# A change to a kernel

A Trainium2 kernel in Tile for eight cores. Each change is traced through the code before it is run; then its result is given, and at the end why.

## The inputs

From the reference program:

~~~python
kernel_name = 'mk_vit_tower_d1_tok_img1024_r4_af52ec'
~~~

The reference program's inputs, by name, type and shape, before any split over the cores:

~~~text
x: bfloat16 [16, 3, 96, 96]
L0_tok_W: bfloat16 [256, 768]
L0_tok_b: bfloat16 [256]
L0_tok_cls_token: bfloat16 [1, 1, 256]
L0_tok_pos_embed: bfloat16 [1, 37, 256]
L0_attn_W_Q: bfloat16 [16, 64, 256]
L0_attn_W_K: bfloat16 [16, 64, 256]
L0_attn_W_V: bfloat16 [16, 64, 256]
L0_attn_W_O: bfloat16 [16, 256, 64]
L0_attn_b_Q: bfloat16 [16, 64]
L0_attn_b_K: bfloat16 [16, 64]
L0_attn_b_V: bfloat16 [16, 64]
L0_attn_b_O: bfloat16 [256]
L0_ffn_W1: bfloat16 [1024, 256]
L0_ffn_b1: bfloat16 [1024]
L0_ffn_W2: bfloat16 [256, 1024]
L0_ffn_b2: bfloat16 [256]
~~~

## The kernel

This version passes the check below.

~~~python
import numpy as np
import ml_dtypes
import concourse.bass as bass
import concourse.tile as tile
from concourse import mybir
from concourse.libnrt import (
    PhysicalAddress,
    get_dma_mask_from_physical,
    logical_to_physical_core_id,
)
F32 = mybir.dt.float32
BF16 = mybir.dt.bfloat16
ALU = mybir.AluOpType
ACTF = mybir.ActivationFunctionType
AX = mybir.AxisListType
NEG = -1.0e30
LN_EPS = 1e-5
Q_EPS = 1e-5
def input_shard_spec():
    return {"x": (("core_a", "core_b", "hbm"), None, None, None)}
def _consts():
    c = np.zeros((128, 680), np.float32)
    c[:, 0:128] = np.eye(128)
    c[0:64, 128:192] = 1.0
    c[64:128, 192:256] = 1.0
    for img in range(2):
        for r in range(37):
            c[r, 256 + 64 * img + r] = 1.0
        c[37, 256 + 64 * img : 256 + 64 * img + 36] = 1.0
        c[38, 256 + 64 * img + 36] = 1.0
    pos = np.array([r + 1 for r in range(36)] + [0])
    m = np.where(pos[None, :] > pos[:, None], NEG, 0.0)
    for h in range(8):
        c[0:37, 384 + 37 * h : 384 + 37 * (h + 1)] = m
    return c
def kernel(tc, ins, outs):
    nc = tc.nc
    out = outs[0]
    x = ins["x"]
    PE = mybir.EngineType.PE
    ctab = nc.inline_tensor(_consts().astype(ml_dtypes.bfloat16), name="ctab")
    from contextlib import ExitStack
    with ExitStack() as st:
        sb = st.enter_context(tc.sbuf_pool(name="sb", bufs=1))
        psH = st.enter_context(tc.psum_pool(name="psH", bufs=1))
        psS = st.enter_context(tc.psum_pool(name="psS", bufs=1))
        psW = st.enter_context(tc.psum_pool(name="psW", bufs=5))
        nc.scalar.preload_act_table_set("natural_log_exp_and_others")
        cst = sb.tile([128, 680], BF16, name="cst")
        nc.scalar.dma_start(out=cst[:], in_=ctab[:, :])
        ident = cst[:, 0:128]
        bones = cst[:, 128:256]
        esel = cst[0:39, 256:384]
        mask = cst[0:37, 384:680]
        wt_nat = sb.tile([128, 2, 768], BF16, name="wt_nat")
        nc.sync.dma_start(out=wt_nat[:], in_=ins["L0_tok_W"][:, :].rearrange("(a p) d -> p a d", p=128))
        x2 = sb.tile([128, 36, 96], BF16, name="x2")
        xv = x[:, :, :, :].rearrange("b c (ph py) w -> py (b c ph) w", py=16)
        for s in range(8):
            eng = (nc.scalar, nc.gpsimd)[s % 2]
            n = 96 - 2 * s
            eng.dma_start(out=x2[s : 128 : 8, :, 0:n], in_=xv[:, :, 2 * s : 96])
        posb = sb.tile([39, 256], BF16, name="posb")
        pe_ = ins["L0_tok_pos_embed"]
        nc.gpsimd.dma_start(out=posb[0:36, :], in_=pe_[0, 1:37, :])
        nc.gpsimd.dma_start(out=posb[36:37, :], in_=pe_[0, 0:1, :])
        nc.gpsimd.dma_start(out=posb[37:38, :], in_=ins["L0_tok_b"][:].unsqueeze(0))
        nc.gpsimd.dma_start(out=posb[38:39, :], in_=ins["L0_tok_cls_token"][0, 0:1, :])
        rows = sb.tile([1, 4, 1024], BF16, name="rows")
        nc.gpsimd.dma_start(out=rows[:, 0, :], in_=ins["L0_attn_b_Q"][:, :].flatten().unsqueeze(0))
        nc.gpsimd.dma_start(out=rows[:, 1, :], in_=ins["L0_attn_b_K"][:, :].flatten().unsqueeze(0))
        nc.gpsimd.dma_start(out=rows[:, 2, :], in_=ins["L0_attn_b_V"][:, :].flatten().unsqueeze(0))
        nc.gpsimd.dma_start(out=rows[:, 3, :], in_=ins["L0_ffn_b1"][:].unsqueeze(0))
        orow = sb.tile([1, 2, 256], BF16, name="orow")
        nc.gpsimd.dma_start(out=orow[:, 0, :], in_=ins["L0_attn_b_O"][:].unsqueeze(0))
        nc.gpsimd.dma_start(out=orow[:, 1, :], in_=ins["L0_ffn_b2"][:].unsqueeze(0))
        wo_nat = sb.tile([128, 2, 16, 64], BF16, name="wo_nat")
        for a in range(2):
            nc.scalar.dma_start(
                out=wo_nat[:, a], in_=ins["L0_attn_W_O"][:, a * 128 : (a + 1) * 128, :].rearrange("i d h -> d i h")
            )
        wT = {}
        for nm in ("Q", "K", "V"):
            wT[nm] = sb.tile([128, 2, 1024], BF16, name=f"w{nm}T")
            nc.sync.dma_start_transpose(out=wT[nm][:], in_=ins[f"L0_attn_W_{nm}"][:, :, :].rearrange("i h m -> (i h) m"))
        w1T = sb.tile([128, 2, 1024], BF16, name="w1T")
        nc.sync.dma_start_transpose(out=w1T[:], in_=ins["L0_ffn_W1"][:, :])
        w2T = sb.tile([128, 8, 256], BF16, name="w2T")
        nc.sync.dma_start_transpose(out=w2T[:], in_=ins["L0_ffn_W2"][:, :])
        ones = sb.tile([128, 128], BF16, name="ones")
        nc.gpsimd.memset(ones[:], 1.0)
        onesf = sb.tile([128, 128], F32, name="onesf")
        nc.gpsimd.memset(onesf[:], 1.0)
        vblk = sb.tile([128, 2, 8, 128], BF16, name="vblk")
        nc.gpsimd.memset(vblk[:], 0.0)
        amat = sb.tile([128, 8, 2, 64], BF16, name="amat")
        nc.gpsimd.memset(amat[:], 0.0)
        zT = sb.tile([128, 8, 2, 64], BF16, name="zT")
        nc.gpsimd.memset(zT[:], 0.0)
        h1T = sb.tile([128, 8, 2, 64], BF16, name="h1T")
        nc.gpsimd.memset(h1T[:], 0.0)
        dummy = sb.tile([128, 1], F32, name="dummy")
        epst = sb.tile([128, 1], F32, name="epst")
        nc.vector.memset(epst[:], LN_EPS)
        gath = sb.tile([128, 8, 256], BF16, name="gath")
        nc.vector.memset(gath[:], 0.0)
        wtT = sb.tile([128, 6, 256], BF16, name="wtT")
        for a in range(2):
            pt = psW.tile([128, 6, 128], BF16, name="pw")
            wv = wt_nat[:, a, :].rearrange("p (c ps j) -> p c j ps", c=3, j=2)
            for cj in range(6):
                nc.tensor.transpose(pt[:, cj, :], wv[:, cj // 2, cj % 2, :], ident)
            (nc.vector.tensor_copy if a == 0 else nc.scalar.copy)(
                out=wtT[:, :, a * 128 : (a + 1) * 128], in_=pt[:]
            )
        H = psH.tile([128, 256], F32, name="H")
        mm = nc.tensor.matmul
        mm(H[:], lhsT=esel, rhs=posb[:], start=True, stop=False, skip_group_check=True)
        for cj in range(6):
            for b in range(2):
                xs = x2[:, b * 18 + (cj // 2) * 6 : b * 18 + (cj // 2) * 6 + 6, :].rearrange(
                    "p ph (pw px) -> p (ph pw) px", px=16
                )[:, :, cj % 2]
                mm(H[64 * b : 64 * b + 36, :], lhsT=xs, rhs=wtT[:, cj, :], start=False, stop=True, skip_group_check=True)
        def layernorm_T(tag):
            stt = sb.tile([128, 6], F32, name=f"st{tag}")
            nc.vector.bn_stats(out=stt[:], in_=H[:])
            mv = sb.tile([128, 2], F32, name=f"mv{tag}")
            nc.vector.bn_aggr(out=mv[:], in_=stt[:])
            rstd = sb.tile([128, 1], F32, name=f"rs{tag}")
            nc.scalar.activation(rstd[:], mv[:, 1:2], ACTF.Ln, bias=epst[:])
            nc.scalar.activation(rstd[:], rstd[:], ACTF.Exp, scale=-0.5)
            xn = sb.tile([128, 256], BF16, name=f"xn{tag}")
            nc.vector.tensor_scalar(
                out=xn[:], in0=H[:], scalar1=mv[:, 0:1], scalar2=rstd[:], op0=ALU.subtract, op1=ALU.mult
            )
            pt = psW.tile([128, 2, 128], BF16, name="pw")
            for k in range(2):
                nc.tensor.transpose(pt[:, k, :], xn[:, k * 128 : (k + 1) * 128], ident)
            xnT = sb.tile([128, 2, 2, 64], BF16, name=f"xnT{tag}")
            nc.vector.tensor_copy(out=xnT[:].rearrange("p k b t -> p k (b t)"), in_=pt[:])
            return xnT
        xnT = layernorm_T("a")
        qk = {}
        for n, nm in enumerate(("Q", "K")):
            qk[nm] = sb.tile([128, 8, 2, 37], BF16, name=f"{nm}T")
            for g in range(2):
                pt = psW.tile([128, 4, 2, 37], F32, name="pw")
                for c in range(4):
                    cc = g * 4 + c
                    sl = slice(cc * 128, (cc + 1) * 128)
                    mm(pt[:, c], lhsT=rows[:, n, sl], rhs=ones[0:1, 0:74], start=True, stop=False)
                    for k in range(2):
                        mm(pt[:, c], lhsT=wT[nm][:, k, sl], rhs=xnT[:, k, :, 0:37], start=False, stop=k == 1)
                (nc.vector.tensor_copy if g == 0 else nc.scalar.copy)(out=qk[nm][:, g * 4 : g * 4 + 4], in_=pt[:])
        S = []
        for par in range(2):
            s = psS.tile([128, 8, 37], F32, name=f"S{par}")
            mm(s[:].rearrange("p c q -> p (c q)"), lhsT=esel[0:37, :], rhs=mask, start=True, stop=False, skip_group_check=True)
            S.append(s)
        for c in range(8):
            for par in range(2):
                ps = slice(64 * par, 64 * par + 64)
                for b in range(2):
                    mm(
                        S[par][64 * b : 64 * b + 37, c, :], lhsT=qk["Q"][ps, c, b, :], rhs=qk["K"][ps, c, b, :],
                        start=False, stop=True, skip_group_check=True,
                    )
        for b in range(2):
            pt = psW.tile([128, 8, 64], F32, name="pw")
            for par in range(2):
                ps = slice(64 * par, 64 * par + 64)
                bv = rows[:, 2, :].rearrange("o (c r h) -> o r c h", r=2, h=64)[:, par]
                mm(pt[ps], lhsT=ones[0:1, 0:64], rhs=bv, start=True, stop=False, skip_group_check=True)
                for k in range(2):
                    wv = wT["V"][:, k, :].rearrange("p (c r h) -> p r c h", r=2, h=64)[:, par]
                    mm(pt[ps], lhsT=xnT[:, k, b, :], rhs=wv, start=False, stop=k == 1, skip_group_check=True)
            for par in range(2):
                ps = slice(64 * par, 64 * par + 64)
                (nc.vector.tensor_copy if par == 0 else nc.scalar.copy)(
                    out=vblk[ps, b, :, 64 * par : 64 * par + 64], in_=pt[ps]
                )
        woT = sb.tile([128, 8, 256], BF16, name="woT")
        for a in range(2):
            pt = psW.tile([128, 8, 128], BF16, name="pw")
            for c in range(8):
                nc.tensor.transpose(pt[:, c, :], wo_nat[:, a, 2 * c : 2 * c + 2, :].rearrange("p i h -> p (i h)"), ident)
            (nc.vector.tensor_copy if a == 0 else nc.scalar.copy)(out=woT[:, :, a * 128 : (a + 1) * 128], in_=pt[:])
        q1 = sb.tile([128, 2, 1024], BF16, name="q1")
        q2 = sb.tile([128, 8, 256], BF16, name="q2")
        for i, (w, q) in enumerate(((w1T, q1), (w2T, q2))):
            wf = w[:].rearrange("p a b -> p (a b)")
            qf = q[:].rearrange("p a b -> p (a b)")
            asum = sb.tile([128, 1], F32, name=f"as{i}")
            scr = sb.tile([128, 2048], BF16, name=f"scr{i}")
            nc.scalar.activation(scr[:], wf, ACTF.Abs, accum_out=asum[:])
            tot = psW.tile([128, 1], F32, name="pw")
            mm(tot[:], lhsT=onesf[:], rhs=asum[:], start=True, stop=True)
            thr = sb.tile([128, 2], F32, name=f"thr{i}")
            nc.vector.tensor_scalar(out=thr[:, 0:1], in0=tot[:], scalar1=0.5 / 262144.0, scalar2=0.5 * Q_EPS, op0=ALU.mult, op1=ALU.add)
            nc.vector.tensor_scalar(out=thr[:, 1:2], in0=tot[:], scalar1=-0.5 / 262144.0, scalar2=-0.5 * Q_EPS, op0=ALU.mult, op1=ALU.add)
            lo = sb.tile([128, 2048], BF16, name=f"lo{i}")
            nc.vector.tensor_scalar(out=lo[:], in0=wf, scalar1=thr[:, 1:2], scalar2=None, op0=ALU.is_lt)
            nc.vector.scalar_tensor_tensor(out=qf, in0=wf, scalar=thr[:, 0:1], in1=lo[:], op0=ALU.is_gt, op1=ALU.subtract)
        for par in range(2):
            mx = sb.tile([128, 8], F32, name=f"mx{par}")
            nc.vector.tensor_reduce(out=mx[:], in_=S[par][:], axis=AX.X, op=ALU.max)
            sd = sb.tile([128, 8, 37], F32, name=f"sd{par}")
            nc.vector.tensor_tensor(
                out=sd[:], in0=S[par][:], in1=mx[:].unsqueeze(2).broadcast_to([128, 8, 37]), op=ALU.subtract
            )
            nc.scalar.activation(amat[:, :, par, 0:37], sd[:], ACTF.Exp, scale=0.125)
        pt = psW.tile([128, 8, 2, 64], BF16, name="pw")
        for c in range(8):
            nc.tensor.transpose(
                pt[:, c].rearrange("p b t -> p (b t)"), amat[:, c].rearrange("p r q -> p (r q)"), ident
            )
        AT = sb.tile([128, 8, 2, 37], BF16, name="AT")
        nc.vector.tensor_copy(out=AT[:, 0:4], in_=pt[:, 0:4, :, 0:37])
        nc.scalar.copy(out=AT[:, 4:8], in_=pt[:, 4:8, :, 0:37])
        for g in range(2):
            cs = slice(g * 4, g * 4 + 4)
            den = psW.tile([128, 4, 2, 37], F32, name="pw")
            mm(den[:].rearrange("p c b t -> p (c b t)"), lhsT=bones, rhs=AT[:, cs].rearrange("p c b t -> p (c b t)"), start=True, stop=True)
            zp = psW.tile([128, 4, 2, 37], F32, name="pw")
            for c in range(4):
                for b in range(2):
                    mm(zp[:, c, b, :], lhsT=vblk[:, b, g * 4 + c, :], rhs=AT[:, g * 4 + c, b, :], start=True, stop=True)
            rden = sb.tile([128, 4, 2, 37], F32, name=f"rden{g}")
            nc.vector.reciprocal(out=rden[:], in_=den[:])
            nc.vector.tensor_tensor(out=zT[:, cs, :, 0:37], in0=zp[:], in1=rden[:], op=ALU.mult)
        mm(H[:], lhsT=ones[0:1, :], rhs=orow[:, 0, :], start=False, stop=True, skip_group_check=True)
        for c in range(8):
            mm(H[:], lhsT=zT[:, c].rearrange("p b t -> p (b t)"), rhs=woT[:, c, :], start=False, stop=True, skip_group_check=True)
        xnT2 = layernorm_T("b")
        for g in range(2):
            pt = psW.tile([128, 4, 2, 37], F32, name="pw")
            for c in range(4):
                cc = g * 4 + c
                sl = slice(cc * 128, (cc + 1) * 128)
                mm(pt[:, c], lhsT=rows[:, 3, sl], rhs=ones[0:1, 0:74], start=True, stop=False)
                for k in range(2):
                    mm(pt[:, c], lhsT=q1[:, k, sl], rhs=xnT2[:, k, :, 0:37], start=False, stop=k == 1)
            dst = h1T[:, g * 4 : g * 4 + 4, :, 0:37]
            if g == 0:
                nc.vector.tensor_scalar(out=dst, in0=pt[:], scalar1=0.0, scalar2=None, op0=ALU.max)
            else:
                nc.scalar.activation(dst, pt[:], ACTF.Relu)
        mm(H[:], lhsT=ones[0:1, :], rhs=orow[:, 1, :], start=False, stop=True, skip_group_check=True)
        for c in range(8):
            mm(H[:], lhsT=h1T[:, c].rearrange("p b t -> p (b t)"), rhs=q2[:, c, :], start=False, stop=True, skip_group_check=True)
        fin = sb.tile([128, 256], BF16, name="fin")
        nc.vector.tensor_copy(out=fin[:], in_=H[:])
        with tc.collective(replica_groups=[list(range(8))], shared_outs=[gath[:]], sems=1) as cc:
            (recv,) = cc.sems
            for arm in tc.SwitchCoreId([mybir.EngineType.Pool]):
                rank = arm.logical % 8
                dst = logical_to_physical_core_id(arm.logical - rank, arm.node_id_4, trn_type="TRN2")
                pa = PhysicalAddress.from_phys(dst)
                mask_e = get_dma_mask_from_physical(arm.pa.phys, dst)
                cc.remote_dma(
                    out_ap=gath[:, rank, :], in_ap=fin[:], remote_sem=recv, local_sem=None,
                    pid=pa.pnc, routing_id=pa.rid, dma_engine_mask=mask_e,
                )
                if rank == 0:
                    total = 0
                    for r in range(8):
                        src = logical_to_physical_core_id(arm.logical + r, arm.node_id_4, trn_type="TRN2")
                        total += bin(get_dma_mask_from_physical(src, dst)).count("1")
                    cc.wait_inc(recv, total, acquire=[gath[:]])
        for b in range(2):
            eng = nc.sync if b == 0 else nc.scalar
            ov = out.rearrange("(r b) t e -> b t r e", b=2)
            eng.dma_start(out=ov[b, 1:37], in_=gath[64 * b : 64 * b + 36])
            eng.dma_start(out=ov[b, 0:1], in_=gath[64 * b + 36 : 64 * b + 37])
~~~

## The check

Each version is built for the chip and then run in the instruction-level simulator with its race detector on. The run must end, and the outputs must be finite and agree with the reference within bounds. A version can fail by a data race, a semaphore race, a deadlock, NaN or inf, wrong values, a read of memory that it has not written, or a refusal by the build. The simulator fills memory that was never written with NaN and refuses most reads of bytes that still belong to an earlier tile. Tile gives a tile its slot at its first write; tiles of one tag take their slots in the order in which the code first writes them, while other ready work may be reordered; a deadlock over slots is found when the kernel is built. The race detector takes semaphore waits and drains, with what follows from them, as order. Queue order serves between TensorE's matmuls and transposes, except in the row-tile case below; on another engine it does not order a compute instruction's write after an earlier compute instruction's read, whatever the distance. It also counts as data races, when nothing orders them, two engines on one PSUM bank and 32-partition quadrant, reads included; two matmuls from different row tiles of one tiling mode into one bank and quadrant; and two Pool instructions in which different Q7 cores both read or both write the same 16 partitions, the cores being counted from each operand's start partition. A wait on an engine's compute instruction covers its earlier compute instructions. Most reads of SBUF or PSUM bytes last written under another tensor's name are refused, padding included.

## Change 1, to the kernel above

~~~diff
--- before.py
+++ after.py
@@ -10,248 +10,364 @@
 )
 F32 = mybir.dt.float32
 BF16 = mybir.dt.bfloat16
+U16 = mybir.dt.uint16
 ALU = mybir.AluOpType
 ACTF = mybir.ActivationFunctionType
 AX = mybir.AxisListType
 NEG = -1.0e30
 LN_EPS = 1e-5
 Q_EPS = 1e-5
+T = 37
+R = 74
+MAGIC = 192.0
 def input_shard_spec():
     return {"x": (("core_a", "core_b", "hbm"), None, None, None)}
 def _consts():
-    c = np.zeros((128, 680), np.float32)
-    c[:, 0:128] = np.eye(128)
-    c[0:64, 128:192] = 1.0
-    c[64:128, 192:256] = 1.0
-    for img in range(2):
-        for r in range(37):
-            c[r, 256 + 64 * img + r] = 1.0
-        c[37, 256 + 64 * img : 256 + 64 * img + 36] = 1.0
-        c[38, 256 + 64 * img + 36] = 1.0
-    pos = np.array([r + 1 for r in range(36)] + [0])
-    m = np.where(pos[None, :] > pos[:, None], NEG, 0.0)
-    for h in range(8):
-        c[0:37, 384 + 37 * h : 384 + 37 * (h + 1)] = m
-    return c
+    a = np.zeros((128, 202), np.float32)
+    a[:, 0:128] = np.eye(128)
+    for b in range(2):
+        for t in range(T):
+            m = 128 + b * T + t
+            a[t, m] = 1.0
+            a[37 if t else 38, m] = 1.0
+    c = np.zeros((128, 293), np.float32)
+    c[0:64, 0:64] = 1.0
+    c[64:128, 64:128] = 1.0
+    for b in range(2):
+        c[np.arange(T), 128 + 64 * b + np.arange(T)] = 1.0
+    c[0:T, 256:293] = np.where(np.arange(T)[None, :] > np.arange(T)[:, None], NEG, 0.0)
+    return a, c
 def kernel(tc, ins, outs):
     nc = tc.nc
     out = outs[0]
     x = ins["x"]
-    PE = mybir.EngineType.PE
-    ctab = nc.inline_tensor(_consts().astype(ml_dtypes.bfloat16), name="ctab")
+    E = mybir.EngineType
+    ca, cb = _consts()
+    ctab_a = nc.inline_tensor(ca.astype(ml_dtypes.bfloat16), name="ctab_a")
+    ctab_b = nc.inline_tensor(cb.astype(ml_dtypes.bfloat16), name="ctab_b")
     from contextlib import ExitStack
     with ExitStack() as st:
         sb = st.enter_context(tc.sbuf_pool(name="sb", bufs=1))
         psH = st.enter_context(tc.psum_pool(name="psH", bufs=1))
-        psS = st.enter_context(tc.psum_pool(name="psS", bufs=1))
-        psW = st.enter_context(tc.psum_pool(name="psW", bufs=5))
+        psS = st.enter_context(tc.psum_pool(name="psS", bufs=2))
+        psW = st.enter_context(tc.psum_pool(name="psW", bufs=3))
+        st.enter_context(tc.manual_schedule(engines={E.PE, E.DVE, E.Activation, E.Pool, E.SP}))
+        mm = nc.tensor.matmul
+        vec, act, pool = nc.vector, nc.scalar, nc.gpsimd
+        def wbank(shape, dt, name="pw"):
+            return psW.tile(shape, dt, name=name)
+        dum = sb.tile([128, 512], BF16, name="dum")
+        vec.memset(dum[:], 0.0)
+        posb = sb.tile([128, 256], BF16, name="posb")
+        vec.memset(posb[:], 0.0)
+        brow = sb.tile([128, 128], BF16, name="brow")
+        vec.memset(brow[:], 0.0)
+        x2 = sb.tile([128, 1184], BF16, name="x2")
+        vec.memset(x2[32:64, :], 0.0)
+        for b in range(2):
+            vec.memset(x2[0:32, b * 592 : b * 592 + 16], 0.0)
+        wt_nat = sb.tile([128, 1792], BF16, name="wt_nat")
+        vec.memset(wt_nat[:, 1536:1792], 0.0)
+        epst = sb.tile([128, 1], F32, name="epst")
+        vec.memset(epst[:], LN_EPS)
+        cst = sb.tile([128, 202], BF16, name="cst")
+        act.dma_start(out=cst[:], in_=ctab_a[:, :])
+        ident = cst[:, 0:128]
+        esel = cst[:, 128:202]
+        for a in range(2):
+            nc.sync.dma_start(
+                out=wt_nat[:, a * 768 : a * 768 + 768], in_=ins["L0_tok_W"][a * 128 : a * 128 + 128, :]
+            )
+        def load_x(eng, b, c):
+            eng.dma_start(
+                out=x2[16 * c : 16 * c + 16, b * 592 + 16 : b * 592 + 592].rearrange("p (h w) -> p h w", w=96),
+                in_=x[b, c, :, :].rearrange("(ph py) w -> py ph w", py=16),
+            )
+        load_x(act, 0, 0)
+        load_x(act, 1, 0)
+        load_x(act, 0, 1)
+        load_x(pool, 1, 1)
+        load_x(pool, 0, 2)
+        load_x(pool, 1, 2)
         nc.scalar.preload_act_table_set("natural_log_exp_and_others")
-        cst = sb.tile([128, 680], BF16, name="cst")
-        nc.scalar.dma_start(out=cst[:], in_=ctab[:, :])
-        ident = cst[:, 0:128]
-        bones = cst[:, 128:256]
-        esel = cst[0:39, 256:384]
-        mask = cst[0:37, 384:680]
-        wt_nat = sb.tile([128, 2, 768], BF16, name="wt_nat")
-        nc.sync.dma_start(out=wt_nat[:], in_=ins["L0_tok_W"][:, :].rearrange("(a p) d -> p a d", p=128))
-        x2 = sb.tile([128, 36, 96], BF16, name="x2")
-        xv = x[:, :, :, :].rearrange("b c (ph py) w -> py (b c ph) w", py=16)
-        for s in range(8):
-            eng = (nc.scalar, nc.gpsimd)[s % 2]
-            n = 96 - 2 * s
-            eng.dma_start(out=x2[s : 128 : 8, :, 0:n], in_=xv[:, :, 2 * s : 96])
-        posb = sb.tile([39, 256], BF16, name="posb")
-        pe_ = ins["L0_tok_pos_embed"]
-        nc.gpsimd.dma_start(out=posb[0:36, :], in_=pe_[0, 1:37, :])
-        nc.gpsimd.dma_start(out=posb[36:37, :], in_=pe_[0, 0:1, :])
-        nc.gpsimd.dma_start(out=posb[37:38, :], in_=ins["L0_tok_b"][:].unsqueeze(0))
-        nc.gpsimd.dma_start(out=posb[38:39, :], in_=ins["L0_tok_cls_token"][0, 0:1, :])
-        rows = sb.tile([1, 4, 1024], BF16, name="rows")
-        nc.gpsimd.dma_start(out=rows[:, 0, :], in_=ins["L0_attn_b_Q"][:, :].flatten().unsqueeze(0))
-        nc.gpsimd.dma_start(out=rows[:, 1, :], in_=ins["L0_attn_b_K"][:, :].flatten().unsqueeze(0))
-        nc.gpsimd.dma_start(out=rows[:, 2, :], in_=ins["L0_attn_b_V"][:, :].flatten().unsqueeze(0))
-        nc.gpsimd.dma_start(out=rows[:, 3, :], in_=ins["L0_ffn_b1"][:].unsqueeze(0))
-        orow = sb.tile([1, 2, 256], BF16, name="orow")
-        nc.gpsimd.dma_start(out=orow[:, 0, :], in_=ins["L0_attn_b_O"][:].unsqueeze(0))
-        nc.gpsimd.dma_start(out=orow[:, 1, :], in_=ins["L0_ffn_b2"][:].unsqueeze(0))
-        wo_nat = sb.tile([128, 2, 16, 64], BF16, name="wo_nat")
+        wnat = {}
+        for nm in ("Q", "K", "V"):
+            wnat[nm] = sb.tile([128, 8, 256], BF16, name=f"w{nm}n")
+        w1n = sb.tile([128, 8, 256], BF16, name="w1n")
+        w2n = sb.tile([128, 2, 1024], BF16, name="w2n")
+        wo_n = sb.tile([128, 2, 16, 64], BF16, name="wo_n")
+        wo_p = sb.tile([128, 16, 2, 64], BF16, name="wo_p")
+        def load_w(nm):
+            nc.sync.dma_start(
+                out=wnat[nm][:], in_=ins[f"L0_attn_W_{nm}"][:, :, :].rearrange("i h m -> (i h) m").rearrange("(c p) m -> p c m", p=128)
+            )
+        load_w("Q")
+        load_w("K")
+        pool.dma_start(out=posb[0:37, :], in_=ins["L0_tok_pos_embed"][0, :, :])
+        pool.dma_start(out=posb[37:38, :], in_=ins["L0_tok_b"][:].unsqueeze(0))
+        pool.dma_start(out=posb[38:39, :], in_=ins["L0_tok_cls_token"][0, 0:1, :])
+        bq_v = lambda nm: ins[f"L0_attn_b_{nm}"][:, :].flatten().rearrange("(c p) -> c p", p=128)
+        pool.dma_start(out=brow[0:8, :], in_=bq_v("Q"))
+        pool.dma_start(out=brow[8:16, :], in_=bq_v("K"))
+        cst2 = sb.tile([128, 293], BF16, name="cst2")
+        pool.dma_start(out=cst2[:], in_=ctab_b[:, :])
+        bones = cst2[:, 0:128]
+        msel = cst2[:, 128:256]
+        mask = cst2[:, 256:293]
+        pool.dma_start(out=brow[16:24, :], in_=bq_v("V"))
+        pool.dma_start(out=brow[24:32, :], in_=ins["L0_ffn_b1"][:].rearrange("(c p) -> c p", p=128))
+        pool.dma_start(out=posb[39:40, :], in_=ins["L0_attn_b_O"][:].unsqueeze(0))
+        pool.dma_start(out=posb[40:41, :], in_=ins["L0_ffn_b2"][:].unsqueeze(0))
+        pool.memset(wnat["V"][0:1, 0, 0:2], 0.0)
+        load_w("V")
+        nc.sync.dma_start(out=w1n[:], in_=ins["L0_ffn_W1"][:, :].rearrange("(c p) m -> p c m", p=128))
+        for r in range(2):
+            nc.sync.dma_start(
+                out=wo_n[:, r].rearrange("p l h -> p (l h)"),
+                in_=ins["L0_attn_W_O"][:, :, :].rearrange("(c r) (g l) h -> r c g (l h)", r=2, l=16)[r],
+            )
+        nc.sync.dma_start(out=w2n[:], in_=ins["L0_ffn_W2"][:, :].rearrange("(a p) f -> p a f", p=128))
+        amat = sb.tile([128, 8, 2, 64], BF16, name="amat")
+        pool.memset(amat[:], 0.0)
+        vblk = sb.tile([128, 2, 8, 128], BF16, name="vblk")
+        pool.memset(vblk[:], 0.0)
+        ones = sb.tile([128, 128], BF16, name="ones")
+        pool.memset(ones[:], 1.0)
+        for h in range(2):
+            pool.tensor_copy(out=wo_p[:, 8 * h : 8 * h + 8], in_=wo_n[:, :, 8 * h : 8 * h + 8].rearrange("p r l h -> p l r h"))
+        pd = wbank([128, 512], F32)
+        for _ in range(8):
+            mm(pd[:], lhsT=dum[:, 0:128], rhs=dum[:], start=True, stop=True, skip_group_check=True)
+        wtT = sb.tile([128, 8, 256], BF16, name="wtT")
         for a in range(2):
-            nc.scalar.dma_start(
-                out=wo_nat[:, a], in_=ins["L0_attn_W_O"][:, a * 128 : (a + 1) * 128, :].rearrange("i d h -> d i h")
-            )
+            pt = wbank([128, 8, 128], BF16)
+            for px in range(16):
+                o = 64 * (px % 2)
+                o0 = a * 768 + px
+                nc.tensor.transpose(pt[o : o + 64, px // 2, :], wt_nat[:, o0 : o0 + 1009 : 16], ident)
+            es = slice(a * 128, a * 128 + 128)
+            vec.tensor_copy(out=wtT[:, 0:5, es], in_=pt[:, 0:5])
+            act.copy(out=wtT[:, 5:8, es], in_=pt[:, 5:8])
+            if a == 0:
+                vec.tensor_copy(out=x2[64:128, 0:1183], in_=x2[0:64, 1:1184])
+        H = psH.tile([128, 256], F32, name="H")
+        Hr = H[0:R, :]
+        mm(Hr, lhsT=esel, rhs=posb[:], start=True, stop=False, skip_group_check=True)
+        for a in range(2):
+            for k in range(8):
+                mm(
+                    H[0:R, a * 128 : a * 128 + 128], lhsT=x2[:, 2 * k : 2 * k + 1169 : 16],
+                    rhs=wtT[:, k, a * 128 : a * 128 + 128], start=False, stop=True, skip_group_check=True,
+                )
         wT = {}
-        for nm in ("Q", "K", "V"):
-            wT[nm] = sb.tile([128, 2, 1024], BF16, name=f"w{nm}T")
-            nc.sync.dma_start_transpose(out=wT[nm][:], in_=ins[f"L0_attn_W_{nm}"][:, :, :].rearrange("i h m -> (i h) m"))
-        w1T = sb.tile([128, 2, 1024], BF16, name="w1T")
-        nc.sync.dma_start_transpose(out=w1T[:], in_=ins["L0_ffn_W1"][:, :])
-        w2T = sb.tile([128, 8, 256], BF16, name="w2T")
-        nc.sync.dma_start_transpose(out=w2T[:], in_=ins["L0_ffn_W2"][:, :])
-        ones = sb.tile([128, 128], BF16, name="ones")
-        nc.gpsimd.memset(ones[:], 1.0)
-        onesf = sb.tile([128, 128], F32, name="onesf")
-        nc.gpsimd.memset(onesf[:], 1.0)
-        vblk = sb.tile([128, 2, 8, 128], BF16, name="vblk")
-        nc.gpsimd.memset(vblk[:], 0.0)
-        amat = sb.tile([128, 8, 2, 64], BF16, name="amat")
-        nc.gpsimd.memset(amat[:], 0.0)
-        zT = sb.tile([128, 8, 2, 64], BF16, name="zT")
-        nc.gpsimd.memset(zT[:], 0.0)
-        h1T = sb.tile([128, 8, 2, 64], BF16, name="h1T")
-        nc.gpsimd.memset(h1T[:], 0.0)
-        dummy = sb.tile([128, 1], F32, name="dummy")
-        epst = sb.tile([128, 1], F32, name="epst")
-        nc.vector.memset(epst[:], LN_EPS)
+        def transposes(nm, g):
+            pt = wbank([128, 2, 4, 128], BF16)
+            for c in range(4):
+                for k in range(2):
+                    nc.tensor.transpose(pt[:, k, c, :], wnat[nm][:, 4 * g + c, k * 128 : k * 128 + 128], ident)
+            return pt
+        def evict_w(eng, nm, g, pt):
+            if nm not in wT:
+                wT[nm] = sb.tile([128, 2, 1024], BF16, name=f"w{nm}T")
+            o = wT[nm][:, :, g * 512 : g * 512 + 512]
+            i = pt[:].rearrange("p k c i -> p k (c i)")
+            (vec.tensor_copy if eng is vec else act.copy)(out=o, in_=i)
+        def ln_stats(tag):
+            stt = sb.tile([128, 6], F32, name=f"st{tag}")
+            vec.bn_stats(out=stt[0:R], in_=Hr)
+            mv = sb.tile([128, 2], F32, name=f"mv{tag}")
+            vec.bn_aggr(out=mv[0:R], in_=stt[0:R])
+            rstd = sb.tile([128, 1], F32, name=f"rs{tag}")
+            act.activation(rstd[0:R], mv[0:R, 1:2], ACTF.Ln, bias=epst[0:R])
+            act.activation(rstd[0:R], rstd[0:R], ACTF.Exp, scale=-0.5)
+            return mv, rstd
+        def ln_apply(tag, mv, rstd):
+            xn = sb.tile([128, 256], BF16, name=f"xn{tag}")
+            vec.tensor_scalar(
+                out=xn[0:R], in0=Hr, scalar1=mv[0:R, 0:1], scalar2=rstd[0:R], op0=ALU.subtract, op1=ALU.mult
+            )
+            pt = wbank([128, 2, R], BF16)
+            for k in range(2):
+                nc.tensor.transpose(pt[:, k, :], xn[0:R, k * 128 : k * 128 + 128], ident[0:R, 0:R])
+            xnT = sb.tile([128, 2, R], BF16, name=f"xnT{tag}")
+            vec.tensor_copy(out=xnT[:], in_=pt[:])
+            return xnT
+        def prefill(o, r0):
+            mm(o, lhsT=brow[:], rhs=ident[:, r0 : r0 + 4].unsqueeze(2).broadcast_to([128, 4, R]),
+               start=True, stop=False, skip_group_check=True)
+        def bank4(t, i):
+            return t[:, i, 0:296].rearrange("p (c r) -> p c r", c=4)
+        ptq0 = transposes("Q", 0)
+        evict_w(act, "Q", 0, ptq0)
+        mv, rstd = ln_stats("a")
+        ptk0 = transposes("K", 0)
+        evict_w(vec, "K", 0, ptk0)
+        qk_ps = []
+        for g in range(2):
+            t = psS.tile([128, 2, 512], F32, name="S")
+            qk_ps.append(t)
+            for i in range(2):
+                prefill(bank4(t, i), 8 * i + 4 * g)
+        xnT = ln_apply("a", mv, rstd)
+        ptq1 = transposes("Q", 1)
+        evict_w(act, "Q", 1, ptq1)
+        ptk1 = transposes("K", 1)
+        evict_w(vec, "K", 1, ptk1)
+        QT = sb.tile([128, 8, R], BF16, name="QT")
+        KT = sb.tile([128, 8, R], BF16, name="KT")
+        for g in range(2):
+            for i, nm in enumerate(("Q", "K")):
+                o = bank4(qk_ps[g], i)
+                for c in range(4):
+                    for k in range(2):
+                        cc = 4 * g + c
+                        mm(o[:, c], lhsT=wT[nm][:, k, cc * 128 : cc * 128 + 128], rhs=xnT[:, k, :],
+                           start=False, stop=k == 1, skip_group_check=True)
+                if i == 0:
+                    vec.tensor_copy(out=QT[:, 4 * g : 4 * g + 4], in_=o)
+                else:
+                    act.copy(out=KT[:, 4 * g : 4 * g + 4], in_=o)
+        S = []
+        for g in range(2):
+            s = psS.tile([128, 2, 512], F32, name="S")
+            S.append(s)
+            sv = [s[:, par, 0:148].rearrange("p (c q) -> p c q", c=4) for par in range(2)]
+            for par in range(2):
+                mm(sv[par], lhsT=msel, rhs=mask.unsqueeze(1).broadcast_to([128, 4, T]), start=True, stop=False, skip_group_check=True)
+            for c in range(4):
+                for par in range(2):
+                    ps = slice(64 * par, 64 * par + 64)
+                    for b in range(2):
+                        rs = slice(b * T, b * T + T)
+                        mm(sv[par][64 * b : 64 * b + T, c, :], lhsT=QT[ps, 4 * g + c, rs], rhs=KT[ps, 4 * g + c, rs],
+                           start=False, stop=True, skip_group_check=True)
+        def softmax(g):
+            sv = S[g][:, :, 0:148].rearrange("p r (c q) -> p r c q", c=4)
+            mx = sb.tile([128, 2, 4], F32, name=f"mx{g}")
+            vec.tensor_reduce(out=mx[:], in_=sv, axis=AX.X, op=ALU.max)
+            sd = sb.tile([128, 2, 4, T], F32, name=f"sd{g}")
+            vec.tensor_tensor(out=sd[:], in0=sv, in1=mx[:].unsqueeze(3).broadcast_to([128, 2, 4, T]), op=ALU.subtract)
+            act.activation(
+                amat[:, 4 * g : 4 * g + 4, :, 0:T].rearrange("p c r q -> p r c q"), sd[:], ACTF.Exp, scale=0.125
+            )
+        softmax(0)
+        ptv = [transposes("V", 0)]
+        evict_w(act, "V", 0, ptv[0])
+        ptv.append(transposes("V", 1))
+        evict_w(vec, "V", 1, ptv[1])
+        softmax(1)
+        for b in range(2):
+            pt = wbank([128, 8, 64], F32)
+            for k in range(2):
+                for par in range(2):
+                    ps = slice(64 * par, 64 * par + T)
+                    wv = wT["V"][:, k, :].rearrange("p (c r h) -> p r c h", r=2, h=64)[:, par]
+                    mm(pt[ps], lhsT=xnT[:, k, b * T : b * T + T], rhs=wv, start=k == 0, stop=k == 1, skip_group_check=True)
+            for par in range(2):
+                ps = slice(64 * par, 64 * par + T)
+                (vec.tensor_copy if par == 0 else act.copy)(out=vblk[ps, b, :, 64 * par : 64 * par + 64], in_=pt[ps])
+        AT = sb.tile([128, 8, 2, T], BF16, name="AT")
+        zT = sb.tile([128, 8, R], BF16, name="zT")
+        def attend_a(g):
+            pt = wbank([128, 4, 2, 64], BF16)
+            for c in range(4):
+                nc.tensor.transpose(pt[:, c].rearrange("p b t -> p (b t)"), amat[:, 4 * g + c].rearrange("p r q -> p (r q)"), ident)
+            vec.tensor_copy(out=AT[:, 4 * g : 4 * g + 4], in_=pt[:, :, :, 0:T])
+        def attend_b(g):
+            cs = slice(4 * g, 4 * g + 4)
+            dz = psS.tile([128, 2, 512], F32, name="S")
+            mm(dz[:, 0, 0:296], lhsT=bones, rhs=AT[:, cs].rearrange("p c b t -> p (c b t)"), start=True, stop=True)
+            zp = bank4(dz, 1)
+            for c in range(4):
+                for b in range(2):
+                    mm(zp[:, c, b * T : b * T + T], lhsT=vblk[:, b, 4 * g + c, :], rhs=AT[:, 4 * g + c, b, :], start=True, stop=True)
+            rden = sb.tile([128, 296], F32, name=f"rden{g}")
+            act.activation(rden[:], dz[:, 0, 0:296], ACTF.Ln)
+            act.activation(rden[:], rden[:], ACTF.Exp, scale=-1.0)
+            vec.tensor_tensor(out=zT[:, cs], in0=zp, in1=rden[:].rearrange("p (c r) -> p c r", c=4), op=ALU.mult)
+        wf = {1: w1n[:].rearrange("p a b -> p (a b)"), 2: w2n[:].rearrange("p a b -> p (a b)")}
+        scl, tern = {}, {}
+        def quant_a(i):
+            ab = sb.tile([128, 2048], BF16, name=f"abs{i}")
+            vec.tensor_scalar(out=ab[:].bitcast(U16), in0=wf[i].bitcast(U16), scalar1=0x7FFF, scalar2=None, op0=ALU.bitwise_and)
+            pt = wbank([128, 512], F32)
+            for j in range(4):
+                mm(pt[:], lhsT=ones[:], rhs=ab[:, j * 512 : j * 512 + 512], start=j == 0, stop=j == 3)
+            tot = sb.tile([128, 1], F32, name=f"tot{i}")
+            scr = sb.tile([128, 512], F32, name=f"scr{i}")
+            act.activation(scr[:], pt[:], ACTF.Copy, accum_out=tot[:])
+            scl[i] = tot
+        def quant_b(i):
+            s = sb.tile([128, 1], F32, name=f"scl{i}")
+            vec.tensor_scalar(out=s[:], in0=scl[i][:], scalar1=1.0 / 262144.0, scalar2=Q_EPS, op0=ALU.mult, op1=ALU.add)
+            vec.reciprocal(out=s[:], in_=s[:])
+            u = sb.tile([128, 2048], BF16, name=f"u{i}")
+            vec.tensor_scalar(out=u[:], in0=wf[i], scalar1=s[:], scalar2=MAGIC, op0=ALU.mult, op1=ALU.add)
+            tern[i] = sb.tile([128, 2048], BF16, name=f"t{i}")
+            vec.tensor_scalar(out=tern[i][:], in0=u[:], scalar1=-MAGIC, scalar2=-1.0, op0=ALU.add, op1=ALU.max)
+        q1 = sb.tile([128, 2, 8, 128], BF16, name="q1")
+        q2 = sb.tile([128, 8, 2, 128], BF16, name="q2")
+        def quant_c(i, h):
+            pt = wbank([128, 8, 128], BF16)
+            for j in range(8):
+                src = tern[1][:].rearrange("p (c k m) -> p c k m", c=8, k=2)[:, j, h] if i == 1 else tern[2][:, h * 1024 + j * 128 : h * 1024 + j * 128 + 128]
+                nc.tensor.transpose(pt[:, j, :], src, ident)
+            dst = q1[:, h] if i == 1 else q2[:, :, h]
+            vec.tensor_scalar(out=dst, in0=pt[:], scalar1=1.0, scalar2=None, op0=ALU.min)
+        woT = sb.tile([128, 16, 8, 16], BF16, name="woT")
+        def wo_part(h, eng):
+            pt = wbank([128, 8, 128], BF16)
+            for l in range(8):
+                nc.tensor.transpose(pt[:, l, :], wo_p[:, 8 * h + l].rearrange("p r h -> p (r h)"), ident)
+            dst = woT[:, 8 * h : 8 * h + 8].rearrange("p l c g -> p l (c g)")
+            (vec.tensor_copy if eng is vec else act.copy)(out=dst, in_=pt[:])
+        def wo_rhs(c):
+            return woT[:, :, c, :].rearrange("p l g -> p g l")
+        attend_a(0)
+        attend_b(0)
+        quant_a(1)
+        attend_a(1)
+        attend_b(1)
+        quant_b(1)
+        wo_part(0, act)
+        wo_part(1, vec)
+        pb = wbank([128, 128], BF16)
+        nc.tensor.transpose(pb[:], brow[:], ident)
+        bvT = sb.tile([128, 8], BF16, name="bvT")
+        vec.tensor_copy(out=bvT[:], in_=pb[:, 16:24])
+        mm(Hr, lhsT=ident[:, 39:40].broadcast_to([128, R]), rhs=posb[:], start=False, stop=True, skip_group_check=True)
+        for c in range(8):
+            mm(Hr, lhsT=bvT[:, c : c + 1].broadcast_to([128, R]), rhs=wo_rhs(c), start=False, stop=True, skip_group_check=True)
+        for c in range(8):
+            mm(Hr, lhsT=zT[:, c], rhs=wo_rhs(c), start=False, stop=True, skip_group_check=True)
+        mv, rstd = ln_stats("b")
+        quant_a(2)
+        quant_c(1, 0)
+        quant_c(1, 1)
+        xnT2 = ln_apply("b", mv, rstd)
+        quant_b(2)
+        quant_c(2, 0)
+        quant_c(2, 1)
+        mm(Hr, lhsT=ident[:, 40:41].broadcast_to([128, R]), rhs=posb[:], start=False, stop=True, skip_group_check=True)
+        h1T = sb.tile([128, 8, R], BF16, name="h1T")
+        ft = psS.tile([128, 2, 512], F32, name="S")
+        for g in range(2):
+            prefill(bank4(ft, g), 24 + 4 * g)
+        for g in range(2):
+            o = bank4(ft, g)
+            for c in range(4):
+                for k in range(2):
+                    mm(o[:, c], lhsT=q1[:, k, 4 * g + c, :], rhs=xnT2[:, k, :], start=False, stop=k == 1, skip_group_check=True)
+            if g == 0:
+                vec.tensor_scalar(out=h1T[:, 0:4], in0=o, scalar1=0.0, scalar2=None, op0=ALU.max)
+            else:
+                act.activation(h1T[:, 4:8], o, ACTF.Relu)
+        for c in range(8):
+            mm(Hr, lhsT=h1T[:, c], rhs=q2[:, c].rearrange("p a d -> p (a d)"), start=False, stop=True, skip_group_check=True)
+        fin = sb.tile([128, 256], BF16, name="fin")
+        vec.tensor_copy(out=fin[0:R], in_=Hr)
         gath = sb.tile([128, 8, 256], BF16, name="gath")
-        nc.vector.memset(gath[:], 0.0)
-        wtT = sb.tile([128, 6, 256], BF16, name="wtT")
-        for a in range(2):
-            pt = psW.tile([128, 6, 128], BF16, name="pw")
-            wv = wt_nat[:, a, :].rearrange("p (c ps j) -> p c j ps", c=3, j=2)
-            for cj in range(6):
-                nc.tensor.transpose(pt[:, cj, :], wv[:, cj // 2, cj % 2, :], ident)
-            (nc.vector.tensor_copy if a == 0 else nc.scalar.copy)(
-                out=wtT[:, :, a * 128 : (a + 1) * 128], in_=pt[:]
-            )
-        H = psH.tile([128, 256], F32, name="H")
-        mm = nc.tensor.matmul
-        mm(H[:], lhsT=esel, rhs=posb[:], start=True, stop=False, skip_group_check=True)
-        for cj in range(6):
-            for b in range(2):
-                xs = x2[:, b * 18 + (cj // 2) * 6 : b * 18 + (cj // 2) * 6 + 6, :].rearrange(
-                    "p ph (pw px) -> p (ph pw) px", px=16
-                )[:, :, cj % 2]
-                mm(H[64 * b : 64 * b + 36, :], lhsT=xs, rhs=wtT[:, cj, :], start=False, stop=True, skip_group_check=True)
-        def layernorm_T(tag):
-            stt = sb.tile([128, 6], F32, name=f"st{tag}")
-            nc.vector.bn_stats(out=stt[:], in_=H[:])
-            mv = sb.tile([128, 2], F32, name=f"mv{tag}")
-            nc.vector.bn_aggr(out=mv[:], in_=stt[:])
-            rstd = sb.tile([128, 1], F32, name=f"rs{tag}")
-            nc.scalar.activation(rstd[:], mv[:, 1:2], ACTF.Ln, bias=epst[:])
-            nc.scalar.activation(rstd[:], rstd[:], ACTF.Exp, scale=-0.5)
-            xn = sb.tile([128, 256], BF16, name=f"xn{tag}")
-            nc.vector.tensor_scalar(
-                out=xn[:], in0=H[:], scalar1=mv[:, 0:1], scalar2=rstd[:], op0=ALU.subtract, op1=ALU.mult
-            )
-            pt = psW.tile([128, 2, 128], BF16, name="pw")
-            for k in range(2):
-                nc.tensor.transpose(pt[:, k, :], xn[:, k * 128 : (k + 1) * 128], ident)
-            xnT = sb.tile([128, 2, 2, 64], BF16, name=f"xnT{tag}")
-            nc.vector.tensor_copy(out=xnT[:].rearrange("p k b t -> p k (b t)"), in_=pt[:])
-            return xnT
-        xnT = layernorm_T("a")
-        qk = {}
-        for n, nm in enumerate(("Q", "K")):
-            qk[nm] = sb.tile([128, 8, 2, 37], BF16, name=f"{nm}T")
-            for g in range(2):
-                pt = psW.tile([128, 4, 2, 37], F32, name="pw")
-                for c in range(4):
-                    cc = g * 4 + c
-                    sl = slice(cc * 128, (cc + 1) * 128)
-                    mm(pt[:, c], lhsT=rows[:, n, sl], rhs=ones[0:1, 0:74], start=True, stop=False)
-                    for k in range(2):
-                        mm(pt[:, c], lhsT=wT[nm][:, k, sl], rhs=xnT[:, k, :, 0:37], start=False, stop=k == 1)
-                (nc.vector.tensor_copy if g == 0 else nc.scalar.copy)(out=qk[nm][:, g * 4 : g * 4 + 4], in_=pt[:])
-        S = []
-        for par in range(2):
-            s = psS.tile([128, 8, 37], F32, name=f"S{par}")
-            mm(s[:].rearrange("p c q -> p (c q)"), lhsT=esel[0:37, :], rhs=mask, start=True, stop=False, skip_group_check=True)
-            S.append(s)
-        for c in range(8):
-            for par in range(2):
-                ps = slice(64 * par, 64 * par + 64)
-                for b in range(2):
-                    mm(
-                        S[par][64 * b : 64 * b + 37, c, :], lhsT=qk["Q"][ps, c, b, :], rhs=qk["K"][ps, c, b, :],
-                        start=False, stop=True, skip_group_check=True,
-                    )
-        for b in range(2):
-            pt = psW.tile([128, 8, 64], F32, name="pw")
-            for par in range(2):
-                ps = slice(64 * par, 64 * par + 64)
-                bv = rows[:, 2, :].rearrange("o (c r h) -> o r c h", r=2, h=64)[:, par]
-                mm(pt[ps], lhsT=ones[0:1, 0:64], rhs=bv, start=True, stop=False, skip_group_check=True)
-                for k in range(2):
-                    wv = wT["V"][:, k, :].rearrange("p (c r h) -> p r c h", r=2, h=64)[:, par]
-                    mm(pt[ps], lhsT=xnT[:, k, b, :], rhs=wv, start=False, stop=k == 1, skip_group_check=True)
-            for par in range(2):
-                ps = slice(64 * par, 64 * par + 64)
-                (nc.vector.tensor_copy if par == 0 else nc.scalar.copy)(
-                    out=vblk[ps, b, :, 64 * par : 64 * par + 64], in_=pt[ps]
-                )
-        woT = sb.tile([128, 8, 256], BF16, name="woT")
-        for a in range(2):
-            pt = psW.tile([128, 8, 128], BF16, name="pw")
-            for c in range(8):
-                nc.tensor.transpose(pt[:, c, :], wo_nat[:, a, 2 * c : 2 * c + 2, :].rearrange("p i h -> p (i h)"), ident)
-            (nc.vector.tensor_copy if a == 0 else nc.scalar.copy)(out=woT[:, :, a * 128 : (a + 1) * 128], in_=pt[:])
-        q1 = sb.tile([128, 2, 1024], BF16, name="q1")
-        q2 = sb.tile([128, 8, 256], BF16, name="q2")
-        for i, (w, q) in enumerate(((w1T, q1), (w2T, q2))):
-            wf = w[:].rearrange("p a b -> p (a b)")
-            qf = q[:].rearrange("p a b -> p (a b)")
-            asum = sb.tile([128, 1], F32, name=f"as{i}")
-            scr = sb.tile([128, 2048], BF16, name=f"scr{i}")
-            nc.scalar.activation(scr[:], wf, ACTF.Abs, accum_out=asum[:])
-            tot = psW.tile([128, 1], F32, name="pw")
-            mm(tot[:], lhsT=onesf[:], rhs=asum[:], start=True, stop=True)
-            thr = sb.tile([128, 2], F32, name=f"thr{i}")
-            nc.vector.tensor_scalar(out=thr[:, 0:1], in0=tot[:], scalar1=0.5 / 262144.0, scalar2=0.5 * Q_EPS, op0=ALU.mult, op1=ALU.add)
-            nc.vector.tensor_scalar(out=thr[:, 1:2], in0=tot[:], scalar1=-0.5 / 262144.0, scalar2=-0.5 * Q_EPS, op0=ALU.mult, op1=ALU.add)
-            lo = sb.tile([128, 2048], BF16, name=f"lo{i}")
-            nc.vector.tensor_scalar(out=lo[:], in0=wf, scalar1=thr[:, 1:2], scalar2=None, op0=ALU.is_lt)
-            nc.vector.scalar_tensor_tensor(out=qf, in0=wf, scalar=thr[:, 0:1], in1=lo[:], op0=ALU.is_gt, op1=ALU.subtract)
-        for par in range(2):
-            mx = sb.tile([128, 8], F32, name=f"mx{par}")
-            nc.vector.tensor_reduce(out=mx[:], in_=S[par][:], axis=AX.X, op=ALU.max)
-            sd = sb.tile([128, 8, 37], F32, name=f"sd{par}")
-            nc.vector.tensor_tensor(
-                out=sd[:], in0=S[par][:], in1=mx[:].unsqueeze(2).broadcast_to([128, 8, 37]), op=ALU.subtract
-            )
-            nc.scalar.activation(amat[:, :, par, 0:37], sd[:], ACTF.Exp, scale=0.125)
-        pt = psW.tile([128, 8, 2, 64], BF16, name="pw")
-        for c in range(8):
-            nc.tensor.transpose(
-                pt[:, c].rearrange("p b t -> p (b t)"), amat[:, c].rearrange("p r q -> p (r q)"), ident
-            )
-        AT = sb.tile([128, 8, 2, 37], BF16, name="AT")
-        nc.vector.tensor_copy(out=AT[:, 0:4], in_=pt[:, 0:4, :, 0:37])
-        nc.scalar.copy(out=AT[:, 4:8], in_=pt[:, 4:8, :, 0:37])
-        for g in range(2):
-            cs = slice(g * 4, g * 4 + 4)
-            den = psW.tile([128, 4, 2, 37], F32, name="pw")
-            mm(den[:].rearrange("p c b t -> p (c b t)"), lhsT=bones, rhs=AT[:, cs].rearrange("p c b t -> p (c b t)"), start=True, stop=True)
-            zp = psW.tile([128, 4, 2, 37], F32, name="pw")
-            for c in range(4):
-                for b in range(2):
-                    mm(zp[:, c, b, :], lhsT=vblk[:, b, g * 4 + c, :], rhs=AT[:, g * 4 + c, b, :], start=True, stop=True)
-            rden = sb.tile([128, 4, 2, 37], F32, name=f"rden{g}")
-            nc.vector.reciprocal(out=rden[:], in_=den[:])
-            nc.vector.tensor_tensor(out=zT[:, cs, :, 0:37], in0=zp[:], in1=rden[:], op=ALU.mult)
-        mm(H[:], lhsT=ones[0:1, :], rhs=orow[:, 0, :], start=False, stop=True, skip_group_check=True)
-        for c in range(8):
-            mm(H[:], lhsT=zT[:, c].rearrange("p b t -> p (b t)"), rhs=woT[:, c, :], start=False, stop=True, skip_group_check=True)
-        xnT2 = layernorm_T("b")
-        for g in range(2):
-            pt = psW.tile([128, 4, 2, 37], F32, name="pw")
-            for c in range(4):
-                cc = g * 4 + c
-                sl = slice(cc * 128, (cc + 1) * 128)
-                mm(pt[:, c], lhsT=rows[:, 3, sl], rhs=ones[0:1, 0:74], start=True, stop=False)
-                for k in range(2):
-                    mm(pt[:, c], lhsT=q1[:, k, sl], rhs=xnT2[:, k, :, 0:37], start=False, stop=k == 1)
-            dst = h1T[:, g * 4 : g * 4 + 4, :, 0:37]
-            if g == 0:
-                nc.vector.tensor_scalar(out=dst, in0=pt[:], scalar1=0.0, scalar2=None, op0=ALU.max)
-            else:
-                nc.scalar.activation(dst, pt[:], ACTF.Relu)
-        mm(H[:], lhsT=ones[0:1, :], rhs=orow[:, 1, :], start=False, stop=True, skip_group_check=True)
-        for c in range(8):
-            mm(H[:], lhsT=h1T[:, c].rearrange("p b t -> p (b t)"), rhs=q2[:, c, :], start=False, stop=True, skip_group_check=True)
-        fin = sb.tile([128, 256], BF16, name="fin")
-        nc.vector.tensor_copy(out=fin[:], in_=H[:])
-        with tc.collective(replica_groups=[list(range(8))], shared_outs=[gath[:]], sems=1) as cc:
+        with tc.collective(replica_groups=[list(range(8))], shared_outs=[gath[0:R]], sems=1) as cc:
             (recv,) = cc.sems
             for arm in tc.SwitchCoreId([mybir.EngineType.Pool]):
                 rank = arm.logical % 8
@@ -259,7 +375,7 @@
                 pa = PhysicalAddress.from_phys(dst)
                 mask_e = get_dma_mask_from_physical(arm.pa.phys, dst)
                 cc.remote_dma(
-                    out_ap=gath[:, rank, :], in_ap=fin[:], remote_sem=recv, local_sem=None,
+                    out_ap=gath[0:R, rank, :], in_ap=fin[0:R, :], remote_sem=recv, local_sem=None,
                     pid=pa.pnc, routing_id=pa.rid, dma_engine_mask=mask_e,
                 )
                 if rank == 0:
@@ -267,9 +383,5 @@
                     for r in range(8):
                         src = logical_to_physical_core_id(arm.logical + r, arm.node_id_4, trn_type="TRN2")
                         total += bin(get_dma_mask_from_physical(src, dst)).count("1")
-                    cc.wait_inc(recv, total, acquire=[gath[:]])
-        for b in range(2):
-            eng = nc.sync if b == 0 else nc.scalar
-            ov = out.rearrange("(r b) t e -> b t r e", b=2)
-            eng.dma_start(out=ov[b, 1:37], in_=gath[64 * b : 64 * b + 36])
-            eng.dma_start(out=ov[b, 0:1], in_=gath[64 * b + 36 : 64 * b + 37])
+                    cc.wait_inc(recv, total, acquire=[gath[0:R]])
+        nc.sync.dma_start(out=out.rearrange("(r b) t e -> (b t) r e", b=2), in_=gath[0:R])
~~~

### Trace

1. The diff, in order.
 - Constants: one table becomes `ctab_a` (identity, `esel`) and `ctab_b` (`bones`, `msel`, `mask`). Tokens become 74 dense rows with CLS first.
 - Pools: psH 1 bank, psS `bufs=2` of two-bank tiles, psW `bufs=3`. `manual_schedule` covers five engines.
 - Loads: `x2`, `wt_nat`, `posb`, `brow` are zeroed in part, then filled by DMA. Weights load naturally instead of by DMA transpose, and `wo_n` is new.
 - Compute: PE transposes build `wT`, `woT`, `q1`, `q2`. The V bias moves behind W_O. Quantization uses a bitwise absolute value and a magic add.
 - Tail: `gath` is allocated late, its `memset` is gone, and one final DMA reads `gath[0:R]`.

2. PSUM space and slots. psH has 1 bank, psS 2 × 2 and psW 3, so 8 of 8. Can a slot wait close a cycle under program order? Each psW tile's readers are written before the third later tile. On psS, both QK tiles are drained to `QT`/`KT` before `S[0]` and `S[1]`. Both softmaxes precede the `dz` tiles, and `ft` takes the slot of the first `dz`. No cycle results. SP's V load waits for a Pool memset that follows only DMAs and memsets, none of which needs SP.

3. Patch indices. `x2[:, 2 * k : 2 * k + 1169 : 16]` gives 74 columns. At k=0 they are 0, 16, …, 1168; at k=3 they start at 6; at k=7 they run 14 to 1182. Column block 0 of each image is zeroed and 16:592 holds the 36 patches. Image 1 starts at 592 = 37·16. The upper half gets `x2[0:64, 1:1184]` into columns 0:1183, so 1182 is written. Rows 32:64 are zeroed before channel 2 lands in 32:48, so rows 48:64 and 112:128 stay zero.

4. Weight side. `wt_nat[:, o0 : o0 + 1009 : 16]` gives 64 columns; the last trip, a=1 and px=15, reaches 768+15+1008 = 1791, inside 1792. For a=0 the last 16 columns are the other half's weights, and for a=1 they are the zeroed tail. Both are finite and meet zero rows of `x2`.

5. Embedding and biases. `esel` picks position row t plus row 37 for t>0 or row 38 for t=0. Rows 39 and 40 carry the output biases, selected later by `ident[:, 39:40]` and `ident[:, 40:41]`. `prefill` picks `brow[r0 + c]`: Q 0–7, K 8–15, FFN 24–31. The rest of `brow` was zeroed. `bvT` takes transposed rows 16:24; probabilities sum to one, so adding b_V through W_O is equal.

6. PSUM bits and row tiles. Does any opening matmul clear a live group? Every prefill or mask matmul is first in its bank. V's `start=k == 0` covers quadrants 0–1 for par 0 and 2–3 for par 1, which the Trainium skill's PSUM page treats as separate zero regions. Bank par of S takes only row tile 64·par, after a full-array mask matmul. H is opened once, over 74 rows, and accumulates on the same columns. No conflict appears.

7. Softmax padding. `msel` writes zeros to rows 37:64 of each half, so exp gives finite ones there. `amat` columns 37:64 were zeroed, so `AT` padding rows are zero. `vblk` outside its blocks is zeroed as well. The denominator contains the maximum term, hence Ln is finite.

8. W_O. `wo_n[p=(c g), r, l, h]` holds `W_O[2c+r, 16g+l, h]`. The transpose gives `woT[(r h), l, c, g]`, and `wo_rhs` walks g then l, which is d = 16g+l. The DMA has `[128, 1024]` on the SBUF side and `[8, 16, 1024]` in DRAM. The counts agree and partitions stay in dim 0 on chip. Whether the builder demands equal shapes is not printed, so a small risk remains.

9. Quantization. The absolute sum is four chunks through `ones`, then a row sum by accumulator. At 192, bf16 spacing is 1, so the write to `u` rounds to integers; `max -1` and `min 1` clip. The threshold is half the mean plus eps, as before. The skill's page on scalar operands gives raw bits for a uint16 stream and an immediate, so 0x7FFF clears the sign. `q1` and `q2` indexes match their matmuls.

10. Vector operands. The softmax subtraction has three free dims in PSUM, two banks, and one SBUF input, so only one PSUM tensor is read. Partial-partition LN reads are all limited to 0:74, which bn_stats, Ln, Exp and the transpose respect.

11. `gath`. Who writes its bytes before the final read? The old line `nc.vector.memset(gath[:], 0.0)` is deleted. The only remaining writer is `out_ap=gath[0:R, rank, :]` with `dst = logical_to_physical_core_id(arm.logical - rank, ...)`, which is the group's core 0 for every sender. On core 0 eight slices arrive and `cc.wait_inc(recv, total, acquire=[gath[0:R]])` covers them.

12. On cores 1 to 7 no arm waits, and no sender targets their SBUF. Yet `nc.sync.dma_start(out=..., in_=gath[0:R])` stands outside the switch and runs on every core. For rank 1, rank 4 and rank 7 alike, 74 × 8 × 256 elements are read without any write. `shared_outs` gives the tile a nominal writer for scheduling but stores no local bytes. The old memset supplied those zeros.

13. Weighing. Arithmetic and indices close. The `wo_n` shape is a possible builder refusal. The strongest finding is the unwritten `gath` read on seven cores, certain on every schedule. It would likely surface as an unwritten read, or as NaN in those cores' outputs. A pass remains possible if only core 0's output and reads are judged, since the old zeros there could not have matched the reference either. The forecast leans to the unwritten read.

Verdict before the run: it reads memory that it has not written, or goes out of bounds (chance of passing: 42 in 100).

### Result

The version read memory that it had not written, or went out of bounds.

~~~text
concourse.bass_interp.WorkerFailure: Worker process crashed during simulation: 8 (exit code 1)
Worker 8 raised RuntimeError: Attempt to read data for sbuf tensor gath_624 (id: 66) accessed memory that's uninitialized
~~~

## Trying a fix

Step 12 found this fault. The message's `gath_624` is the tile `gath`; Worker 8 fails on the closing `in_=gath[0:R]`, because change 1 deleted the memset. Zeros are needed before the collective; an early write supplies them and leaves the last DMA on every core.

~~~diff
--- before.py
+++ after.py
@@ -71,4 +71,6 @@
         epst = sb.tile([128, 1], F32, name="epst")
         vec.memset(epst[:], LN_EPS)
+        gath = sb.tile([128, 8, 256], BF16, name="gath")
+        vec.memset(gath[:], 0.0)
         cst = sb.tile([128, 202], BF16, name="cst")
         act.dma_start(out=cst[:], in_=ctab_a[:, :])
@@ -367,5 +369,4 @@
         fin = sb.tile([128, 256], BF16, name="fin")
         vec.tensor_copy(out=fin[0:R], in_=Hr)
-        gath = sb.tile([128, 8, 256], BF16, name="gath")
         with tc.collective(replica_groups=[list(range(8))], shared_outs=[gath[0:R]], sems=1) as cc:
             (recv,) = cc.sems
~~~

The memset fills all of `gath` on each core, and `shared_outs` names those bytes, so peer writes should follow it as in the original kernel. The tile already existed, so the space total is unchanged, and the vector memset waits for nothing. The stopped core had reached the last DMA, which speaks for the earlier reads. Wrong values or a race hidden by the stop remain possible. Chance of passing: 83 in 100.

The patched version passed the check.

The run confirms that `gath` holds defined bytes at the closing DMA, and that no second fault stood behind it in the simulator; the patched version was not run on a chip. The patch cures the fault. It gives up only the late allocation and puts one more memset on the vector queue. It fills 128 partitions where 74 are read, so `gath[0:R]` would be enough. Moving the allocation and adding the memset were tested together, so the need for the move is not proven.

## Why change 1 failed

The deciding rule is the checker's: a DMA such as the closing one may not read memory never written. `cc.wait_inc` executes nothing itself, stands under `if rank == 0`, and makes that core's later accesses to `gath[0:R]` wait; it writes nothing for the rest. Before the change the memset on every core protected the closing DMAs. On a chip the read would likely just copy stale bytes into an output that holds no result there anyway, so this looks like an objection of the checker only (not run).

The trace in hindsight. The forecast was right. Steps 11 and 12 decided it. Step 2 holds: the psS order is two QK tiles, two S tiles, two `dz`, then `ft`, so with `bufs=2` the seventh tile shares the first `dz`'s slot. Step 1 is inexact on one point: `posb` and `brow` are zeroed whole, not in part; nothing turns on it. The doubt in steps 8 and 13 about the `wo_n` DMA shapes is settled for this build: the failing version reached simulation, and the patched version passed with those lines unchanged. Step 13's doubt, whether reads on the other seven cores are judged, is likely settled too.

To carry over. When a change drops the initial memset of a buffer that remote writes fill on some cores only, or only in part, check whether any core still reads bytes of it that nothing else writes there.
